# A change to a kernel

A Trainium2 kernel in raw Bass. Each change is traced through the code before it is run; then its result is given, and at the end why.

## The inputs

From the reference program:

~~~python
kernel_name = 'mk_macaron_d1_jaxref_r8_fdc018'
_drawn_inputs = setup_inputs
def setup_inputs(seed: int=0):
    np.random.seed(seed)
    _w = jnp.asarray
    def _L0_attn_setup():
        import jax, jax.numpy as jnp
        import numpy as np
        D_MODEL = 256
        N_HEADS = 16
        HEAD_DIM = D_MODEL // N_HEADS
        key = jax.random.key(seed)
        ks = jax.random.split(key, 5)
        b, l, d = (2, 256, D_MODEL)
        x = jax.random.normal(ks[0], (b, l, d), dtype=jnp.float32)
        s_qkv = 1.0 / np.sqrt(d)
        W_qkv = jax.random.uniform(ks[1], (3 * d, d), dtype=jnp.float32, minval=-s_qkv, maxval=s_qkv)
        b_qkv = jax.random.uniform(ks[2], (3 * d,), dtype=jnp.float32, minval=-s_qkv, maxval=s_qkv)
        W_out = jax.random.uniform(ks[3], (d, d), dtype=jnp.float32, minval=-s_qkv, maxval=s_qkv)
        b_out = jax.random.uniform(ks[4], (d,), dtype=jnp.float32, minval=-s_qkv, maxval=s_qkv)
        return {'x': x, 'W_qkv': W_qkv, 'b_qkv': b_qkv, 'W_out': W_out, 'b_out': b_out}
    _L0_attn_in = _L0_attn_setup()
    def _L0_ffn_setup():
        import jax, jax.numpy as jnp
        import numpy as np
        HIDDEN = 256
        N_EXPERTS = 8
        N_SHARED = 2
        TOP_K = 2
        MOE_FF = 176
        SHARED_FF = N_SHARED * MOE_FF
        SCALE = 2.5
        BATCH, SEQ = (2, 128)
        key = jax.random.key(seed)
        ks = jax.random.split(key, 8)
        s = 0.02
        return {'hidden_states': jax.random.normal(ks[0], (BATCH, SEQ, HIDDEN), jnp.float32), 'gate_w': jax.random.normal(ks[1], (N_EXPERTS, HIDDEN), jnp.float32) * s, 'shared_wg': jax.random.normal(ks[2], (SHARED_FF, HIDDEN), jnp.float32) * s, 'shared_wu': jax.random.normal(ks[3], (SHARED_FF, HIDDEN), jnp.float32) * s, 'shared_wd': jax.random.normal(ks[4], (HIDDEN, SHARED_FF), jnp.float32) * s, 'exp_wg': jax.random.normal(ks[5], (N_EXPERTS, MOE_FF, HIDDEN), jnp.float32) * s, 'exp_wu': jax.random.normal(ks[6], (N_EXPERTS, MOE_FF, HIDDEN), jnp.float32) * s, 'exp_wd': jax.random.normal(ks[7], (N_EXPERTS, HIDDEN, MOE_FF), jnp.float32) * s}
    _L0_ffn_in = _L0_ffn_setup()
    _d = {'L0_attn_x': _L0_attn_in['x'], 'L0_attn_W_qkv': _L0_attn_in['W_qkv'], 'L0_attn_b_qkv': _L0_attn_in['b_qkv'], 'L0_attn_W_out': _L0_attn_in['W_out'], 'L0_attn_b_out': _L0_attn_in['b_out'], 'L0_ffn_gate_w': _L0_ffn_in['gate_w'], 'L0_ffn_shared_wg': _L0_ffn_in['shared_wg'], 'L0_ffn_shared_wu': _L0_ffn_in['shared_wu'], 'L0_ffn_shared_wd': _L0_ffn_in['shared_wd'], 'L0_ffn_exp_wg': _L0_ffn_in['exp_wg'], 'L0_ffn_exp_wu': _L0_ffn_in['exp_wu'], 'L0_ffn_exp_wd': _L0_ffn_in['exp_wd']}
    _x0 = _d['L0_attn_x']
    _d['L0_attn_x'] = jax.random.normal(jax.random.fold_in(jax.random.key(seed), 1), (4, 1024, 256), dtype=_x0.dtype)
    del _x0
    return _d
def setup_inputs(seed=0):
    import zlib
    import numpy as np
    out = dict(_drawn_inputs(seed))
    spreads = {}
    factors = {'L0_ffn_shared_wg': 2.873,
     'L0_ffn_shared_wu': 2.839,
     'L0_ffn_shared_wd': 2.84,
     'L0_ffn_gate_w': 3.099,
     'L0_ffn_exp_wg': 2.689}
    for name, (base, spread) in spreads.items():
        noise = np.random.default_rng([zlib.crc32(name.encode()), seed]).standard_normal(out[name].shape)
        drawn = base * np.exp(spread * noise) if base else spread * noise
        out[name] = jnp.asarray(drawn.astype(out[name].dtype))
    for name, factor in factors.items():
        out[name] = (out[name] * factor).astype(out[name].dtype)
    return out
~~~

## The kernel

This version passes the check below. Parts that the changes do not touch are left out, as marked.

~~~python
from contextlib import ExitStack
import concourse.bass as bass
from concourse import mybir
ALU = mybir.AluOpType
ACT = mybir.ActivationFunctionType
AX = mybir.AxisListType
F32 = mybir.dt.float32
F32R = mybir.dt.float32r
BF16 = mybir.dt.bfloat16
I32 = mybir.dt.int32
U32 = mybir.dt.uint32
ds = bass.ds
P = 128
# ... lines 14 to 25 left out
def since(n, k):
    return not isinstance(n, int) or n >= k
# ... lines 28 to 36 left out
    def sem(name):
        made.append(nc.alloc_semaphore(f"{tag}_{name}"))
        return made[-1]
    stack.callback(clear)
    return sem
class Shapes:
    def __init__(self, x, w_up, w_down, gate):
        self.B, self.L, self.D = x.shape
        self.T = self.B * self.L
# ... lines 46 to 53 left out
        self.HD = 16
        self.HEADS = self.D // self.HD
        self.G = self.HEADS // 4
        assert self.NS == 2 and self.NC == 2 and 0 < self.TAIL < P and self.NT % 4 == 0 and self.NJ % 4 == 0
def feed_forward(nc, tag, S, X, ST, MV, ident, w_up, w_down, w_shared, gate, xn_dram, y_dram, out_dram):
    D, NT, NU, NS, FF, E, NJ, TAIL = S.D, S.NT, S.NU, S.NS, S.FF, S.E, S.NJ, S.TAIL
    NG = NT * TOP_K
    with ExitStack() as ctx:
        def sb(name, shape, dt=F32):
            return ctx.enter_context(nc.sbuf_tensor(f"{tag}_{name}", shape, dt))
# ... lines 64 to 74 left out
        X2 = X[:, :, :].rearrange("p t d -> p (t d)")
# ... lines 76 to 78 left out
        with ExitStack() as c1:
            sem = semaphores(nc, c1, f"{tag}1")
            def sb1(name, shape, dt=F32):
                return c1.enter_context(nc.sbuf_tensor(f"{tag}1_{name}", shape, dt))
            def ps1(name, shape):
                return c1.enter_context(nc.psum_tensor(f"{tag}1_{name}", shape, F32))
# ... lines 85 to 99 left out
            SC = sb1("SC", [P, NT, E])
# ... lines 101 to 135 left out
            CH = NG // 8
# ... lines 137 to 164 left out
            rows = sem("rows")
# ... lines 166 to 182 left out
            def _(sp):
                sp.dma_start(GW[:, :, :], gate.rearrange("(c p) e -> p c e", p=P)).then_inc(gate_in, 16)
                def load_unit(u):
# ... lines 186 to 190 left out
                    for at, rows, dst in down_parts(u):
                        src = w_shared[at:at + rows, :] if u < NS else w_down[u - NS, at:at + rows, :]
                        sp.dma_start(stageD[0:rows, b, dst, :], src).then_inc(raw_in[b], 16)
# ... lines 194 to 200 left out
            def _(pool):
# ... lines 202 to 209 left out
                for u in range(NU):
# ... lines 211 to 213 left out
                    wu = slice(u * 2 * FF, (u + 1) * 2 * FF)
                    pool.wait_ge(weights_hi, hi_target(u))
                    nc.gpsimd.tensor_tensor(WUl[:, :, wu], up, WUh[:, :, wu].bitcast(F32), ALU.subtract)
                    for _, rows, slot in down_parts(u):
                        if u < NS:
                            chunk = 2 if slot == 1 else u
                            hi, lo = WSh[0:rows, chunk, :], WSl[0:rows, chunk, :]
                        else:
                            wd = slice((u - NS) * D, (u - NS + 1) * D)
                            hi, lo = WDh[slot][:, wd], WDl[slot][:, wd]
                        last = nc.gpsimd.tensor_tensor(lo, stageD[0:rows, b, slot, :], hi.bitcast(F32), ALU.subtract)
# ... lines 225 to 235 left out
            def _(act):
# ... lines 237 to 245 left out
                def weights_high(u, b):
# ... lines 247 to 251 left out
                    for _, rows, slot in down_parts(u if shared else NS):
                        if shared:
                            hi = WSh[0:rows, 2 if slot == 1 else u, :]
                        else:
                            hi = WDh[slot][:, ds((u - NS) * D, D)]
                        nc.scalar.activation(hi, stageD[0:rows, b, slot, :], ACT.Copy).then_inc(weights_hi, 1)
# ... lines 258 to 288 left out
            def _(dve):
# ... lines 290 to 336 left out
                src = SC
                wide = [P, NT, E]
                for k in range(TOP_K):
                    link(nc.vector.tensor_reduce(M12[:, k, :], src[:, :, :], AX.X, ALU.max))
                    link(nc.vector.tensor_tensor(EQ[:, :, :], src[:, :, :],
                                                 M12[:, k, :].unsqueeze(2).to_broadcast(wide), ALU.is_equal))
                    link(nc.vector.tensor_tensor(PR[:, :, :], EQ[:, :, :],
                                                 prio[:, :].unsqueeze(1).to_broadcast(wide), ALU.mult))
                    link(nc.vector.tensor_reduce(PMAX[:, :], PR[:, :, :], AX.X, ALU.max))
                    link(nc.vector.tensor_tensor(OH[:, k, :, :], PR[:, :, :],
                                                 PMAX[:, :].unsqueeze(2).to_broadcast(wide), ALU.is_equal))
                    if k == 0:
                        link(nc.vector.scalar_tensor_tensor(SC2[:, :, :], OH[:, 0, :, :], -4.0, SC[:, :, :],
                                                            ALU.mult, ALU.add))
                        src = SC2
# ... lines 352 to 377 left out
                for k in range(TOP_K):
                    link(nc.vector.tensor_tensor(EQ[:, :, :], OH[:, k, :, :],
                                                 SLOT[:, :, :].rearrange("p e t -> p t e"), ALU.mult))
                    link(nc.vector.tensor_reduce(SL[:, k, :], EQ[:, :, :], AX.X, ALU.add))
# ... lines 382 to 392 left out
                link(nc.vector.tensor_reduce(UF[:, :], GE[:, :, :], AX.X, ALU.add))
                link(nc.vector.tensor_scalar(unit_i[:, :], UF[:, :], float(E - 1), float(NS), ALU.min, ALU.add))
                for n in range(8):
                    if n >= 2:
                        dve.wait_ge(tok_done, n - 1)
                    part = slice(n * CH, (n + 1) * CH)
                    nc.vector.tensor_tensor(EQT[:, n % 2, :, :],
                                            row_f[:, 0:NJ].unsqueeze(1).to_broadcast([P, CH, NJ]),
                                            TF[:, part].unsqueeze(2).to_broadcast([P, CH, NJ]),
                                            ALU.is_equal).then_inc(onehot, 1)
                    nc.vector.tensor_tensor(RSEL[:, n % 2, :, :],
                                            row_f[:, :].unsqueeze(1).to_broadcast([P, CH, P]),
                                            RF[:, part].unsqueeze(2).to_broadcast([P, CH, P]),
                                            ALU.is_equal).then_inc(rows, 1)
# ... lines 407 to 411 left out
            def _(pe):
# ... lines 413 to 449 left out
                for n in range(8):
                    pe.wait_ge(rows, n + 1)
# ... lines 452 to 459 left out
        shared_stage(nc, tag, S, X, ST, MV, RSTD, W12, slots_u, ident, WUh, WUl, WSh, WSl, y_dram, out_dram)
def split_passes(n_chunks):
    return [(c, a, b) for c in range(n_chunks) for a, b in ((0, 0), (0, 1), (1, 0))]
def expert_stage(nc, tag, S, ident, WUh, WUl, WDh, WDl, tok_u, unit_i, xn_dram, y_dram):
    D, FF, NU, NS, NJ, TAIL = S.D, S.FF, S.NU, S.NS, S.NJ, S.TAIL
    with ExitStack() as c2:
        def sb(name, shape, dt=F32):
            return c2.enter_context(nc.sbuf_tensor(f"{tag}2_{name}", shape, dt))
        def ps(name):
            return [c2.enter_context(nc.psum_tensor(f"{tag}2_{name}{i}", [P, 512], F32)) for i in range(2)]
        sem = semaphores(nc, c2, f"{tag}2")
# ... lines 471 to 564 left out
        def _(pe):
# ... lines 566 to 599 left out
            def down(j, k, turn=0):
# ... lines 601 to 605 left out
                for i, (c, a, b) in enumerate(plan):
                    rows = P if c == 0 else TAIL
                    last = nc.tensor.matmul(ps_y[k % 2][:, 0:D], hs[a][0:rows, k % 2, c * P:(c + 1) * P],
# ... lines 609 to 628 left out
def shared_stage(nc, tag, S, X, ST, MV, RSTD, W12, slots_u, ident, WUh, WUl, WSh, WSl, y_dram, out_dram):
    D, FF, NT, NS = S.D, S.FF, S.NT, S.NS
    HC = 3
    HF = NS * FF
    with ExitStack() as c3:
        def sb(name, shape, dt=F32):
            return c3.enter_context(nc.sbuf_tensor(f"{tag}3_{name}", shape, dt))
        def ps(name):
            return [c3.enter_context(nc.psum_tensor(f"{tag}3_{name}{i}", [P, 512], F32)) for i in range(2)]
        sem = semaphores(nc, c3, f"{tag}3")
# ... lines 639 to 646 left out
        X2 = X[:, :, :].rearrange("p t d -> p (t d)")
# ... lines 648 to 777 left out
        def _(pe):
# ... lines 779 to 803 left out
            def down(t, k):
# ... lines 805 to 808 left out
                for i, (c, a, b) in enumerate(plan):
                    rows = min(P, HF - c * P)
                    last = nc.tensor.matmul(ps_y[k % 2][:, 0:D], hs[a][0:rows, k % 2, c * P:(c + 1) * P],
                                            W_down[b][0:rows, c, :], start=i == 0, stop=i == len(plan) - 1)
# ... lines 813 to 827 left out
def attention(nc, S, X, ST, MV, ident, w_qkv, b_qk, b_v, w_out, b_out):
    with ExitStack() as ctx:
        V = ctx.enter_context(nc.sbuf_tensor("V", [P, S.NT, S.HEADS, S.HD + 1], F32))
        qk_dram = nc.dram_tensor("qk_scratch", (S.B, S.G, 2, P, S.L), F32, kind="Internal").ap()
        x_dram = nc.dram_tensor("x_scratch", (S.T, S.D), F32, kind="Internal").ap()
        project_stage(nc, S, X, ST, MV, ident, w_qkv, b_qk, b_v, V, qk_dram, x_dram)
        softmax_stage(nc, S, ident, V, X, qk_dram)
        output_stage(nc, S, X, ST, ident, w_out, b_out, x_dram)
def project_stage(nc, S, X, ST, MV, ident, w_qkv, b_qk, b_v, V, qk_dram, x_dram):
    D, NT, HD, HEADS, G, L = S.D, S.NT, S.HD, S.HEADS, S.G, S.L
    GF = D // G
    W = 4 * P
    assert G == 4
    NW = S.T // W
    with ExitStack() as c:
        def sb(name, shape, dt=F32):
            return c.enter_context(nc.sbuf_tensor(f"p_{name}", shape, dt))
        def ps(name, n=2):
            return [c.enter_context(nc.psum_tensor(f"p_{name}{i}", [P, 512], F32)) for i in range(n)]
        sem = semaphores(nc, c, "p")
# ... lines 848 to 850 left out
        BQK = sb("BQK", [P, G])
# ... lines 852 to 854 left out
        xs = [sb("xh", [P, 2, 2, W], F32R), sb("xl", [P, 2, 2, W], F32R)]
        QKh = sb("QKh", [P, G, W], F32R)
        QKl = sb("QKl", [P, G, W], F32R)
        ps_x, ps_qk, ps_v = ps("ps_x"), ps("ps_qk"), ps("ps_v")
        X2 = X[:, :, :].rearrange("p t d -> p (t d)")
# ... lines 860 to 864 left out
        ones = sem("ones")
# ... lines 866 to 876 left out
        qk_out = [sem(f"qk_out{i}") for i in range(G)]
# ... lines 878 to 881 left out
        def _(sp):
# ... lines 883 to 886 left out
            sp.dma_start(x_dram.rearrange("(t p) d -> p t d", p=P), X[:, :, :]).then_inc(x_out, 16)
            for n in range(NW * G):
                w, g = n // G, n % G
                cols = slice(w % 2 * W, (w % 2 + 1) * W)
                sp.wait_ge(qkh_done, n + 1)
                sp.dma_start(qk_dram[w // 2, g, 0, :, cols], QKh[:, g, :].bitcast(F32)).then_inc(qk_out[g], 16)
                sp.wait_ge(qkl_done, n + 1)
                sp.dma_start(qk_dram[w // 2, g, 1, :, cols], QKl[:, g, :].bitcast(F32)).then_inc(qk_out[g], 16)
            for i in range(G):
# ... lines 896 to 898 left out
        def _(pool):
            nc.gpsimd.memset(V[:, :, :, HD:HD + 1], 1.0).then_inc(ones, 1)
# ... lines 901 to 904 left out
        def _(act):
# ... lines 906 to 919 left out
            for w, k in steps(act, NW, 2):
                for g in range(G):
                    if until(w, 1, NW):
                        x_high(w + 1, 1 - k, g)
                    act.wait_ge(qk_done, G * w + g + 1)
# ... lines 925 to 929 left out
        def _(dve):
# ... lines 931 to 938 left out
            nc.vector.tensor_scalar(RSTD[:, :], MV[:, :, 1], EPS, None, ALU.add).then_inc(rstd_in, 1)
            dve.wait_ge(rstd_out, 1)
            link(nc.vector.reciprocal(RSTD[:, :], RSTD[:, :]))
            dve.wait_ge(weights_in, 48)
            dve.wait_ge(ones, 1)
            def normalise(w, i):
                if since(w, 1):
                    dve.wait_ge(xT_done, 4 * w + i - 3)
                t = 4 * w + i
                nc.vector.tensor_scalar(XN[:, i, :], X2[:, ds(t * D, D)], MV2[:, ds(2 * t, 1)],
                                        RSTD[:, ds(t, 1)], ALU.subtract, ALU.mult).then_inc(xn_ready, 1)
            def x_low(w, k, i):
                dve.wait_ge(xh_done, 4 * w + i + 1)
                nc.vector.tensor_tensor(xs[1][:, k, :, i * P:(i + 1) * P],
                                        ps_x[i % 2][:, 0:D].rearrange("p (c n) -> p c n", c=2),
                                        xs[0][:, k, :, i * P:(i + 1) * P].bitcast(F32),
                                        ALU.subtract).then_inc(xl_done, 1)
            for i in range(4):
                normalise(0, i)
            dve.wait_ge(weights_hi, 2)
            nc.vector.tensor_tensor(Wl[:, 0, :], WR[:, 0, :], Wh[:, 0, :].bitcast(F32),
                                    ALU.subtract).then_inc(weights, 1)
            for i in range(4):
                x_low(0, 0, i)
            normalise(1, 0)
            for w, k in steps(dve, NW, 2):
                for g in range(G):
                    if g + 1 < G and until(w, 1, NW):
                        normalise(w + 1, g + 1)
                    if g + 1 == G and until(w, 2, NW):
                        normalise(w + 2, 0)
                    if until(w, 1, NW):
                        x_low(w + 1, 1 - k, g)
                    dve.wait_ge(qkh_done, G * w + g + 1)
                    nc.vector.scalar_tensor_tensor(QKl[:, g, :], ps_qk[g % 2][:, :], BQK[:, g:g + 1],
                                                   QKh[:, g, :].bitcast(F32), ALU.add,
                                                   ALU.subtract).then_inc(qkl_done, 1)
                    t = 4 * w + g
                    dve.wait_ge(v_done, t + 1)
                    nc.vector.tensor_tensor(
                        V2[:, ds(t * (HEADS * (HD + 1)), HEADS * (HD + 1))]
                        .rearrange("p (h e) -> p h e", h=HEADS)[:, :, 0:HD],
                        ps_v[g % 2][:, 0:D].rearrange("p (h e) -> p h e", h=HEADS),
                        BV[:, :].rearrange("p (h e) -> p h e", h=HEADS), ALU.add).then_inc(v_copied, 1)
        @block.tensor
        def _(pe):
            Ws = (Wh, Wl)
            def transpose_x(w, i):
                pe.wait_ge(xn_ready, 4 * w + i + 1)
                if i >= 2 or since(w, 1):
                    pe.wait_ge(xl_done, 4 * w + i - 1)
                for c in range(2):
                    last = nc.tensor.transpose(ps_x[i % 2][:, c * P:(c + 1) * P],
                                               XN[:, i, c * P:(c + 1) * P], ident[:, :])
                last.then_inc(xT_done, 1)
            for i in range(4):
                transpose_x(0, i)
            pe.wait_ge(weights, 2)
            for w, k in steps(pe, NW, 2):
                pe.wait_ge(xl_done, 4 * w + 4)
                for g in range(G):
                    if until(w, 1, NW):
                        transpose_x(w + 1, g)
                    if g >= 2 or since(w, 1):
                        pe.wait_ge(qkl_done, G * w + g - 1)
                    for i, (c, a, b) in enumerate(split_passes(2)):
                        wt = Ws[a][:, c, 2 * g * GF:2 * (g + 1) * GF]
                        last = nc.tensor.matmul(ps_qk[g % 2][:, :], wt, xs[b][:, k, c, :], start=i == 0, stop=i == 5)
                    last.then_inc(qk_done, 1)
                    if g >= 2 or since(w, 1):
                        pe.wait_ge(v_copied, 4 * w + g - 1)
                    for i, (c, a, b) in enumerate(split_passes(2)):
                        last = nc.tensor.matmul(ps_v[g % 2][:, 0:D], xs[a][:, k, c, g * P:(g + 1) * P],
                                                Ws[b][:, c, 2 * D:3 * D], start=i == 0, stop=i == 5)
                    last.then_inc(v_done, 1)
def softmax_stage(nc, S, ident, V, ATT, qk_dram):
    D, NT, HD, HEADS, G, L = S.D, S.NT, S.HD, S.HEADS, S.G, S.L
    NG = S.B * G
    NQ = L // P
    W = 512
# ... lines 1019 to 1027 stand in the diff
    NB = len(B_STEPS)
    DIAGONAL = [n for n, (hf, i) in enumerate(B_STEPS) if i >= 4 * hf]
    A_UNITS = []
# ... lines 1031 to 1045 stand in the diff
    b_cost = [GH * (min(W, (hf + 1) * W - i * P)) for hf, i in B_STEPS]
    A_BESIDE = [[] for _ in B_STEPS]
    gone = 0
    for one in beside:
        step = next(n for n in range(NB) if gone * sum(b_cost) < sum(b_cost[:n + 1]) * sum(a_cost))
        A_BESIDE[step].append(one)
# ... lines 1052 to 1059 stand in the diff
            return c.enter_context(nc.sbuf_tensor(f"s_{name}", shape, dt))
        def ps(name, shape):
            return c.enter_context(nc.psum_tensor(f"s_{name}", shape, F32))
# ... lines 1063 to 1073 stand in the diff
        OS = sb("OS", [P, W])
        RC = sb("RC", [P, 4, GH])
        identb = sb("identb", [P, P], BF16)
        zero_b = sb("zero_b", [P, GH, P], BF16)
        neg = sb("neg", [P, GH, P], BF16)
        ps_a = [ps(f"ps_a{i}", [P, W]) for i in range(RING)]
        ps_b = [ps(f"ps_b{i}", [P, W]) for i in range(RING)]
        ps_o = ps("ps_o", [P, W])
        ps_t = ps("ps_t", [P, W])
        ATT2 = ATT[:, :, :].rearrange("p t d -> p (t d)")
# ... lines 1084 to 1101 stand in the diff
        o_copied = sem("o_copied")
        oT_done = sem("oT_done")
        recip = sem("recip")
        att_done = sem("att_done")
        block = c.enter_context(nc.Block())
        def turn(g, k, back):
            return g - back, (k - back) % 4
        @block.sync
        def _(sp):
            def load(g):
                k = g % 4
# ... lines 1113 to 1137 stand in the diff
                if g + 1 < NG:
                    place_max(g + 1)
                if g + 4 < NG:
                    load(g + 4)
        @block.gpsimd
        def _(pool):
            nc.gpsimd.memset(zero_b[:, :, :], 0.0).then_inc(consts, 1)
            pool.wait_ge(consts, 1)
# ... lines 1146 to 1153 stand in the diff
                batch = V2[:, ds(g // G * NQ, NQ), g % G * GH * V1:(g % G + 1) * GH * V1]
                nc.gpsimd.tensor_copy(VG[g % 4][:, :, :], batch).then_inc(values, 1)
            for g in range(3):
                prepare(g)
            for g in range(NG):
                k = g % 4
                for n in range(NB):
                    if n in DIAGONAL:
                        for pair in range(2):
                            u = 2 * n + pair
                            pool.wait_ge(exp_done, GH * NB * g + 2 * u + 2)
                            tile = PR[:, u % SLOTS, :, 0:P]
                            nc.gpsimd.affine_select(out=tile, in_=tile, compare_op=ALU.is_ge, fill=0.0, base=0,
                                                    pattern=[[0, 2], [1, P]], channel_multiplier=-1)\
                                .then_inc(masked, 1)
                    if n == 3 and until(g, 3, NG):
                        prepare(g + 3)
        @block.scalar
        def _(act):
            def max_high(g, k):
                act.wait_ge(maxT_done, g + 1)
                if since(g, 1):
                    p, pk = turn(g, k, 1)
                    act.wait_ge(max_rows[pk], PLACE * (quarter(p, pk) + 1))
                nc.scalar.activation(NMh[:, :], ps_t[0:GH * NQ, 0:P], ACT.Copy).then_inc(maxh_done, 1)
            def copy_output(g, hf):
                act.wait_ge(pv_done, NB * g + (4 if hf == 0 else NB))
                if hf == 1 or since(g, 1):
                    act.wait_ge(oT_done, 2 * g + hf)
                nc.scalar.activation(OS[:, :], ps_o[:, :], ACT.Copy).then_inc(o_copied, 1)
            max_high(0, 0)
            for g, k in steps(act, NG, 4):
                for n, (hf, i) in enumerate(B_STEPS):
# ... lines 1187 to 1193 stand in the diff
                                             scale=SCALE).then_inc(exp_done, 1)
                    if n == 4:
                        copy_output(g, 0)
                    if n == MAX_T and until(g, 1, NG):
                        max_high(g + 1, (k + 1) % 4)
# ... lines 1199 to 1227 stand in the diff
                nc.vector.tensor_tensor(NMl[:, :], ps_t[0:GH * NQ, 0:P], NMh[:, :].bitcast(F32),
                                        ALU.subtract).then_inc(maxl_done, 1)
            def normalise(g, k, hf):
                turned = ps_t[:, :].rearrange("p (j h r) -> p j h r", j=4, h=GH)
                dve.wait_ge(oT_done, 2 * g + hf + 1)
                if hf == 1 or since(g, 1):
                    dve.wait_ge(att_done, 2 * g + hf)
                nc.vector.reciprocal(RC[:, :, :], turned[:, :, :, HD]).then_inc(recip, 1)
                dve.wait_ge(recip, 2 * g + hf + 1)
                half_rows = ATT2[:, ds((quarter(g, k) * NQ + 4 * hf) * D, 4 * D)].rearrange("p (j d) -> p j d", j=4)
                nc.vector.tensor_tensor(
                    half_rows[:, :, k * GF:(k + 1) * GF].rearrange("p j (h e) -> p j h e", h=GH),
                    turned[:, :, :, 0:HD], RC[:, :, :].unsqueeze(3).to_broadcast([P, 4, GH, HD]),
                    ALU.mult).then_inc(att_done, 1)
            a_units(0, range(NA))
            combine(0)
            max_low(0)
            a_units(1, range(AHEAD))
            for g, k in steps(dve, NG, 4):
                for n in range(NB):
                    for groups, v in A_BESIDE[n]:
                        if until(g, groups, NG):
                            a_units(g + groups, [v])
                            if v == NA - 1:
                                combine(g + 1)
                    if n == 1 and since(g, 1):
                        normalise(*turn(g, k, 1), 1)
                    if n == MAX_T - 1:
                        normalise(g, k, 0)
                    if n == MAX_T and until(g, 1, NG):
                        max_low(g + 1)
            normalise(NG - 1, 3, 1)
        @block.tensor
# ... lines 1261 to 1298 stand in the diff
                if n == 0:
                    pe.wait_ge(values, g + 1)
                if i == 0 and (n > 0 or since(g, 1)):
                    pe.wait_ge(o_copied, 2 * g + hf)
                pe.wait_ge(exp_done, GH * NB * g + GH * (n + 1))
                if n in DIAGONAL:
                    pe.wait_ge(masked, 2 * len(DIAGONAL) * g + 2 * DIAGONAL.index(n) + 2)
                for h in range(GH):
                    last = nc.tensor.matmul(ps_o[32 * h:32 * h + V1, lo:W], VG[k][:, i, h * V1:(h + 1) * V1],
                                            PR[:, (2 * n + h // 2) % SLOTS, h % 2, 0:W - lo],
                                            start=i == 0, stop=i == 4 * hf + 3, skip_group_check=True)
                last.then_inc(pv_done, 1)
            def turn_output(g, hf):
                pe.wait_ge(o_copied, 2 * g + hf + 1)
                if hf == 1:
                    if until(g, 1, NG):
                        pe.wait_ge(maxl_done, g + 2)
                    else:
                        pe.wait_ge(att_done, 2 * g + 1)
                elif since(g, 1):
                    pe.wait_ge(att_done, 2 * g)
                else:
                    pe.wait_ge(maxl_done, 1)
                for j in range(4):
                    last = nc.tensor.transpose(ps_t[:, j * P:(j + 1) * P], OS[:, j * P:(j + 1) * P], ident[:, :])
                last.then_inc(oT_done, 1)
            pe.wait_ge(consts, 3)
            pe.wait_ge(presets, 1)
            a_units(0, 0, range(NA))
            turn_max(0)
            a_units(1, 1, range(AHEAD))
# ... lines 1330 to 1338 stand in the diff
                                turn_output(g - 1, 1)
                            if n == MAX_T - 1:
# ... lines 1341 to 1347 stand in the diff
                pv_step(g, k, NB - 1)
            turn_output(NG - 1, 1)
def output_stage(nc, S, X, ST, ident, w_out, b_out, x_dram):
    D, NT = S.D, S.NT
    with ExitStack() as c:
        def sb(name, shape, dt=F32):
            return c.enter_context(nc.sbuf_tensor(f"o_{name}", shape, dt))
        def ps(name):
            return [c.enter_context(nc.psum_tensor(f"o_{name}{i}", [P, 512], F32)) for i in range(4)]
        sem = semaphores(nc, c, "o")
        WR = sb("WR", [P, 2, D])
        Ws = [sb("Wh", [P, 2, D], F32R), sb("Wl", [P, 2, D], F32R)]
        BO = sb("BO", [P, D])
        AT = sb("AT", [P, 4, D])
        xs = [sb("ah", [P, 4, D], F32R), sb("al", [P, 4, D], F32R)]
        ST2 = ST[:, :, :].rearrange("p t s -> p (t s)")
        ps_x, ps_y = ps("ps_x"), ps("ps_y")
        X2 = X[:, :, :].rearrange("p t d -> p (t d)")
        XI = sb("XI", [P, NT, D])
        XI2 = XI[:, :, :].rearrange("p t d -> p (t d)")
        x_tiles = x_dram.rearrange("(t p) d -> p t d", p=P)
        NW = NT // 4
        x_in = [sem(f"x_in{i}") for i in range(NW)]
        weights_in = sem("weights_in")
        weights = sem("weights")
        row_ready = sem("row_ready")
        biased = sem("biased")
        xT_done = sem("xT_done")
        xh_done = sem("xh_done")
        xl_done = sem("xl_done")
        y_done = sem("y_done")
        x_done = sem("x_done")
        stats = sem("stats")
        block = c.enter_context(nc.Block())
        @block.sync
        def _(sp):
            sp.dma_start(WR[:, :, :], w_out.rearrange("(c p) f -> p c f", p=P)).then_inc(weights_in, 16)
            sp.dma_start(BO[:, :], b_out.rearrange("(a f) -> a f", a=1).to_broadcast([P, D])).then_inc(weights_in, 16)
            for w in range(NW):
                tiles = slice(4 * w, 4 * w + 4)
                sp.dma_start(XI[:, tiles, :], x_tiles[:, tiles, :]).then_inc(x_in[w], 16)
        @block.gpsimd
        def _(pool):
            pool.wait_ge(weights_in, 32)
            for w in range(NW):
                pool.wait_ge(x_in[w], 16)
                tiles = XI[:, 4 * w:4 * w + 4, :]
                nc.gpsimd.tensor_tensor(tiles, tiles, BO[:, :].unsqueeze(1).to_broadcast([P, 4, D]),
                                        ALU.add).then_inc(biased, 1)
        @block.scalar
        def _(act):
            def fix_rows(t, k):
                if since(t, 4):
                    act.wait_ge(xT_done, t - 3)
                nc.scalar.activation(AT[:, k, :], X2[:, ds(t * D, D)], ACT.Copy).then_inc(row_ready, 1)
            def x_high(t, k):
                act.wait_ge(xT_done, t + 1)
                if since(t, 4):
                    act.wait_ge(y_done, t - 3)
                nc.scalar.activation(xs[0][:, k, :], ps_x[k][:, 0:D], ACT.Copy).then_inc(xh_done, 1)
            for t in range(3):
                fix_rows(t, t)
            x_high(0, 0)
            for t, k in steps(act, NT, 4):
                if until(t, 3, NT):
                    fix_rows(t + 3, (k + 3) % 4)
                if until(t, 1, NT):
                    x_high(t + 1, (k + 1) % 4)
        @block.vector
        def _(dve):
            dve.wait_ge(weights_in, 32)
            nc.vector.tensor_copy(Ws[0][:, :, :], WR[:, :, :]).then_inc(weights, 1)
            dve.wait_ge(weights, 1)
            nc.vector.tensor_tensor(Ws[1][:, :, :], WR[:, :, :], Ws[0][:, :, :].bitcast(F32),
                                    ALU.subtract).then_inc(weights, 1)
            def x_low(t, k):
                dve.wait_ge(xh_done, t + 1)
                nc.vector.tensor_tensor(xs[1][:, k, :], ps_x[k][:, 0:D], xs[0][:, k, :].bitcast(F32),
                                        ALU.subtract).then_inc(xl_done, 1)
            def statistics(t):
# ... lines 1428 to 1463 left out
def macaron(nc, x, w_up, w_down, w_shared, gate, w_qkv, b_qk, b_v, w_out, b_out, out):
    S = Shapes(x, w_up, w_down, gate)
    x_rows = x.rearrange("b l d -> (b l) d")
    out_rows = out.rearrange("b l d -> (b l) d")
    with ExitStack() as ctx:
        xn_dram = nc.dram_tensor("xn_scratch", (S.T, S.D), F32, kind="Internal").ap()
        y_dram = nc.dram_tensor("y_scratch", (S.NJ * P, S.D), F32, kind="Internal").ap()
        X = ctx.enter_context(nc.sbuf_tensor("X", [P, S.NT, S.D], F32))
# ... lines 1472 to 1477 left out
        def tiles(n):
            return slice(n * S.NT // 4, (n + 1) * S.NT // 4)
        ident_done = nc.alloc_semaphore("ident_done")
        with nc.Block() as block:
            @block.sync
            def _(sp):
                for n in range(4):
                    sp.dma_start(X[:, tiles(n), :], x_tiles[:, tiles(n), :]).then_inc(x_in[n], 16)
            @block.vector
            def _(dve):
                for n in range(4):
                    dve.wait_ge(x_in[n], 16)
                    for t in range(S.NT)[tiles(n)]:
                        last = nc.vector.bn_stats(ST[:, t, :], X[:, t, :])
# ... lines 1492 to 1500 left out
        feed_forward(nc, "f1", S, X, ST, MV, ident, w_up, w_down, w_shared, gate, xn_dram, y_dram, None)
        attention(nc, S, X, ST, MV, ident, w_qkv, b_qk, b_v, w_out, b_out)
        feed_forward(nc, "f2", S, X, ST, MV, ident, w_up, w_down, w_shared, gate, xn_dram, y_dram, out_rows)
# ... lines 1504 to 1536 left out
~~~

## The check

Each version is built for the chip and then run in the instruction-level simulator with its race detector on. The run must end, and the outputs must be finite and agree with the reference within bounds. A version can fail by a data race, a semaphore race, a deadlock, NaN or inf, wrong values, a read of memory that it has not written, or a refusal by the build. The simulator fills memory that was never written with NaN and refuses most reads of bytes that still belong to an earlier tile.

## Change 1, to the kernel above

~~~diff
--- before.py
+++ after.py
@@ -1019,9 +1019,9 @@
     GH = HEADS // G
     GF = D // G
     V1 = HD + 1
-    PH = 2 * HD
-    R = 3 * PH
+    R = 3 * HD
     RM = R + 2
+    TILE = P // 2
     SCALE = float(HD) ** -0.5
     NEG = -1e30
     B_STEPS = [(hf, i) for hf in range(2) for i in range(4 * hf + 4)]
@@ -1031,15 +1031,15 @@
     for i in range(NQ):
         for s in range(1 + i // 4):
             keys = min((i + 1) * P - s * W, W)
-            wide = W // keys
-            starts = range(0, GH, wide)
-            A_UNITS += [(i, s, h, min(wide, GH - h), keys) for h in starts]
+            wide = min(W // keys, 2)
+            A_UNITS += [(i, s, hp, wide, keys) for hp in range(0, 2, wide)]
     RING = 3
     while len(A_UNITS) % RING:
         at = max(n for n, unit in enumerate(A_UNITS) if unit[3] > 1)
         i, s, h, heads, keys = A_UNITS[at]
         A_UNITS[at:at + 1] = [(i, s, h, 1, keys), (i, s, h + 1, heads - 1, keys)]
     NA = len(A_UNITS)
+    NA2 = 2 * NA
     a_cost = [heads * keys + 64 for _, _, _, heads, keys in A_UNITS]
     AHEAD = next(v for v in range(NA) if sum(a_cost[:v]) * 3 >= sum(a_cost))
     beside = [(1, v) for v in range(AHEAD, NA)] + [(2, v) for v in range(AHEAD)]
@@ -1052,8 +1052,8 @@
         gone += a_cost[one[1]]
     MAX_T = 1 + max(n for n in range(NB) if (1, NA - 1) in A_BESIDE[n])
     SLOTS = 6
-    LOAD = 9 * 16
-    PLACE = 2 * 16
+    LOAD = 12 * 16
+    PLACE = 4 * 16
     assert GH == 4 and D // G == 64 and GH * NB % RING == 0 and NB * 2 % SLOTS == 0 and MAX_T < NB
     with ExitStack() as c:
         def sb(name, shape, dt=F32):
@@ -1063,11 +1063,11 @@
         sem = semaphores(nc, c, "s")
         def ring(name, n):
             return [sem(f"{name}{i}") for i in range(n)]
-        QO = [sb(f"QO{i}", [P, GH, L], F32R) for i in range(4)]
+        QO = [sb(f"QO{i}", [P, 2, L], F32R) for i in range(4)]
         KO = [sb(f"KO{i}", [P, 2, L], F32R) for i in range(4)]
         VG = [sb(f"VG{i}", [P, NQ, GH * V1]) for i in range(4)]
         PR = sb("PR", [P, SLOTS, 2, W])
-        MX = sb("MX", [P, GH, NQ, 2])
+        MX = sb("MX", [P, 2, 2, NQ, 2])
         NM = sb("NM", [P, GH * NQ])
         NMh = sb("NMh", [GH * NQ, P], F32R)
         NMl = sb("NMl", [GH * NQ, P], F32R)
@@ -1084,18 +1084,17 @@
         V2 = V[:, :, :, :].rearrange("p t h e -> p t (h e)")
         consts = sem("consts")
         presets = sem("presets")
-        zeros = ring("zeros", 2)
         ones = sem("ones")
         values = sem("values")
         operands = ring("operands", 4)
-        a_done = sem("a_done")
+        a_done = ring("a_done", 2)
         a_read = sem("a_read")
         max_ready = sem("max_ready")
         maxT_done = sem("maxT_done")
         maxh_done = sem("maxh_done")
         maxl_done = sem("maxl_done")
         max_rows = ring("max_rows", 4)
-        b_done = sem("b_done")
+        b_done = ring("b_done", 2)
         exp_done = sem("exp_done")
         masked = sem("masked")
         pv_done = sem("pv_done")
@@ -1113,25 +1112,23 @@
                 if g >= 4:
                     sp.wait_ge(pv_done, NB * (g - 3))
                 for part, (q, kk) in enumerate(((0, 0), (0, 1), (1, 0))):
-                    at = part * PH
-                    keys = qk_dram[g // G, g % G, kk, GF:2 * GF, :].rearrange("(r c) l -> r c l", c=2)
-                    sp.dma_start(KO[k][at:at + PH, :, :].bitcast(F32), keys).then_inc(operands[k], 16)
-                    for hp in range(2):
-                        rows = slice(at + hp * HD, at + (hp + 1) * HD)
-                        queries = qk_dram[g // G, g % G, q, hp * PH:(hp + 1) * PH, :]\
-                            .rearrange("(r c) l -> r c l", c=2)
-                        sp.dma_start(QO[k][rows, 2 * hp:2 * hp + 2, :].bitcast(F32), queries)\
-                            .then_inc(operands[k], 16)
+                    for c in range(2):
+                        rows = slice(c * TILE + part * HD, c * TILE + (part + 1) * HD)
+                        keys = qk_dram[g // G, g % G, kk, GF:2 * GF, :].rearrange("(h e c) l -> c e h l", h=2, c=2)
+                        sp.dma_start(KO[k][rows, :, :].bitcast(F32), keys[c]).then_inc(operands[k], 16)
+                        queries = qk_dram[g // G, g % G, q, 0:GF, :].rearrange("(h e c) l -> c e h l", h=2, c=2)
+                        sp.dma_start(QO[k][rows, :, :].bitcast(F32), queries[c]).then_inc(operands[k], 16)
             def place_max(g):
                 k = g % 4
                 sp.wait_ge(maxh_done, g + 1)
                 sp.wait_ge(maxl_done, g + 1)
                 for r, src in enumerate((NMh, NMl)):
-                    sp.dma_start(QO[k][R + r:R + r + 1, :, :].bitcast(F32), src[:, :].bitcast(F32))\
-                        .then_inc(max_rows[k], 16)
+                    for c in range(2):
+                        row = c * TILE + R + r
+                        sp.dma_start(QO[k][row:row + 1, :, :].bitcast(F32),
+                                     src[c * 2 * NQ:(c + 1) * 2 * NQ, :].bitcast(F32)).then_inc(max_rows[k], 16)
             for g in range(4):
-                sp.wait_ge(zeros[g % 2], g // 2 + 1)
-                sp.wait_ge(ones, g + 1)
+                sp.wait_ge(ones, 2 * g + 2)
                 load(g)
             place_max(0)
             for g in range(NG):
@@ -1146,8 +1143,6 @@
             nc.gpsimd.affine_select(out=neg[:, :, :], in_=zero_b[:, :, :], compare_op=ALU.is_ge, fill=NEG, base=0,
                                     pattern=[[0, GH], [-1, P]], channel_multiplier=1).then_inc(consts, 1)
             nc.gpsimd.tensor_copy(identb[:, :], ident[:, :]).then_inc(consts, 1)
-            for k in (1, 3):
-                nc.gpsimd.memset(QO[k][0:RM, :, :].bitcast(F32), 0.0).then_inc(zeros[1], 1)
             def prepare(g):
                 if g >= 4:
                     pool.wait_ge(pv_done, NB * (g - 3))
@@ -1187,7 +1182,7 @@
                     lo = max(0, i * P - hf * W)
                     for h in range(GH):
                         u = GH * n + h
-                        act.wait_ge(b_done, GH * NB * g + u + 1)
+                        act.wait_ge(b_done[u % 2], GH // 2 * NB * g + u // 2 + 1)
                         if h == 0 and (n >= SLOTS // 2 or since(g, 1)):
                             act.wait_ge(pv_done, NB * g + n + 1 - SLOTS // 2)
                         nc.scalar.activation(PR[:, u // 2 % SLOTS, u % 2, 0:W - lo], ps_b[u % RING][:, lo:W], ACT.Exp,
@@ -1199,29 +1194,28 @@
                 copy_output(g, 1)
         @block.vector
         def _(dve):
-            nc.vector.memset(QO[0][0:RM, :, :].bitcast(F32), 0.0).then_inc(zeros[0], 1)
-            nc.vector.memset(KO[0][R:RM, :, :].bitcast(F32), 1.0).then_inc(ones, 1)
+            for k in range(4):
+                for c in range(2):
+                    rows = slice(c * TILE + 32, (c + 1) * TILE)
+                    nc.vector.memset(KO[k][rows, :, :].bitcast(F32), 1.0).then_inc(ones, 1)
             nc.vector.memset(ps_o[:, :], 0.0)
-            nc.vector.memset(MX[:, :, :, :], -3e38).then_inc(presets, 1)
-            nc.vector.memset(KO[1][R:RM, :, :].bitcast(F32), 1.0).then_inc(ones, 1)
-            nc.vector.memset(QO[2][0:RM, :, :].bitcast(F32), 0.0).then_inc(zeros[0], 1)
-            for k in (2, 3):
-                nc.vector.memset(KO[k][R:RM, :, :].bitcast(F32), 1.0).then_inc(ones, 1)
+            nc.vector.memset(MX[:, :, :, :, :], -3e38).then_inc(presets, 1)
             dve.wait_ge(presets, 1)
             def a_units(g, units):
                 for v in units:
-                    i, s, h, heads, keys = A_UNITS[v]
+                    i, s, hp, heads, keys = A_UNITS[v]
                     if v == 0 and since(g, 1):
                         dve.wait_ge(max_ready, g)
-                    dve.wait_ge(a_done, NA * g + v + 1)
-                    nc.vector.tensor_reduce(MX[:, h:h + heads, i, s],
-                                            ps_a[v % RING][:, 0:heads * keys].rearrange("p (h n) -> p h n", h=heads),
-                                            AX.X, ALU.max).then_inc(a_read, 1)
+                    for c in range(2):
+                        dve.wait_ge(a_done[c], NA * g + v + 1)
+                        scores = ps_a[(2 * v + c) % RING][:, 0:heads * keys].rearrange("p (h n) -> p h n", h=heads)
+                        nc.vector.tensor_reduce(MX[:, c, hp:hp + heads, i, s], scores, AX.X,
+                                                ALU.max).then_inc(a_read, 1)
             def combine(g):
-                dve.wait_ge(a_read, NA * (g + 1))
+                dve.wait_ge(a_read, NA2 * (g + 1))
                 if since(g, 1):
                     dve.wait_ge(maxT_done, g)
-                nc.vector.tensor_reduce(NM[:, :].rearrange("p (h i) -> p h i", h=GH), MX[:, :, :, :], AX.X,
+                nc.vector.tensor_reduce(NM[:, :], MX[:, :, :, :, :].rearrange("p c h i s -> p (c h i) s"), AX.X,
                                         ALU.max, negate=True).then_inc(max_ready, 1)
             def max_low(g):
                 dve.wait_ge(maxh_done, g + 1)
@@ -1261,38 +1255,46 @@
         def _(pe):
             def a_units(g, k, units):
                 for v in units:
-                    i, s, h0, heads, keys = A_UNITS[v]
+                    i, s, hp0, heads, keys = A_UNITS[v]
                     diagonal = s == i // 4
+                    banks = [ps_a[(2 * v + c) % RING] for c in range(2)]
                     if v == 0:
                         pe.wait_ge(operands[k], LOAD * (quarter(g, k) + 1))
-                    if v >= RING or since(g, 1):
-                        pe.wait_ge(a_read, NA * g + v + 1 - RING)
+                    if v >= 1 or since(g, 1):
+                        pe.wait_ge(a_read, NA2 * g + 2 * v + 2 - RING)
                     if diagonal:
-                        scores = ps_a[v % RING][:, 0:heads * keys].rearrange("p (h n) -> p h n", h=heads)
-                        nc.tensor.matmul(scores[:, :, keys - P:keys], identb[:, :], neg[:, 0:heads, :],
-                                         start=True, stop=False, skip_group_check=True)
-                    for h in range(h0, h0 + heads):
-                        at = (h - h0) * keys
-                        last = nc.tensor.matmul(ps_a[v % RING][:, at:at + keys], QO[k][0:R, h, i * P:(i + 1) * P],
-                                                KO[k][0:R, h % 2, s * W:s * W + keys], start=not diagonal,
-                                                stop=True, skip_group_check=True)
-                    last.then_inc(a_done, 1)
+                        for c in range(2):
+                            scores = banks[c][:, 0:heads * keys].rearrange("p (h n) -> p h n", h=heads)
+                            nc.tensor.matmul(scores[:, :, keys - P:keys], identb[:, :], neg[:, 0:heads, :],
+                                             start=True, stop=False, skip_group_check=True)
+                    for hp in range(hp0, hp0 + heads):
+                        at = (hp - hp0) * keys
+                        for c in range(2):
+                            rows = slice(c * TILE, c * TILE + R)
+                            last = nc.tensor.matmul(banks[c][:, at:at + keys], QO[k][rows, hp, i * P:(i + 1) * P],
+                                                    KO[k][rows, hp, s * W:s * W + keys], start=not diagonal,
+                                                    stop=True, skip_group_check=True)
+                            if hp == hp0 + heads - 1:
+                                last.then_inc(a_done[c], 1)
             def turn_max(g):
                 pe.wait_ge(max_ready, g + 1)
                 if since(g, 1):
                     pe.wait_ge(att_done, 2 * g - 1)
                 nc.tensor.transpose(ps_t[0:GH * NQ, 0:P], NM[:, :], ident[:, :]).then_inc(maxT_done, 1)
-            def b_unit(g, k, n, h):
+            def b_pair(g, k, n, hp):
                 hf, i = B_STEPS[n]
                 lo = max(0, i * P - hf * W)
-                u = GH * n + h
+                u = GH * n + 2 * hp
                 if u == 0:
                     pe.wait_ge(operands[k], LOAD * (quarter(g, k) + 1))
                     pe.wait_ge(max_rows[k], PLACE * (quarter(g, k) + 1))
-                if u >= RING or since(g, 1):
-                    pe.wait_ge(exp_done, GH * NB * g + u + 1 - RING)
-                nc.tensor.matmul(ps_b[u % RING][:, lo:W], KO[k][0:RM, h % 2, i * P:(i + 1) * P],
-                                 QO[k][0:RM, h, hf * W + lo:(hf + 1) * W], start=True, stop=True).then_inc(b_done, 1)
+                if u >= 2 or since(g, 1):
+                    pe.wait_ge(exp_done, GH * NB * g + u + 2 - RING)
+                for c in range(2):
+                    rows = slice(c * TILE, c * TILE + RM)
+                    nc.tensor.matmul(ps_b[(u + c) % RING][:, lo:W], KO[k][rows, hp, i * P:(i + 1) * P],
+                                     QO[k][rows, hp, hf * W + lo:(hf + 1) * W],
+                                     start=True, stop=True).then_inc(b_done[c], 1)
             def pv_step(g, k, n):
                 hf, i = B_STEPS[n]
                 lo = max(0, i * P - hf * W)
@@ -1330,9 +1332,9 @@
             for g, k in steps(pe, NG, 4):
                 for n in range(NB):
                     turns = list(A_BESIDE[n])
-                    for h in range(GH):
-                        b_unit(g, k, n, h)
-                        if h == GH - 1:
+                    for hp in range(2):
+                        b_pair(g, k, n, hp)
+                        if hp == 1:
                             if n >= 1:
                                 pv_step(g, k, n - 1)
                             if n == 1 and since(g, 1):
@@ -1341,7 +1343,7 @@
                                 turn_output(g, 0)
                             if n == MAX_T and until(g, 1, NG):
                                 turn_max(g + 1)
-                        for _ in range(-(-len(turns) // (GH - h))):
+                        for _ in range(-(-len(turns) // (2 - hp))):
                             groups, v = turns.pop(0)
                             if until(g, groups, NG):
                                 a_units(g + groups, (k + groups) % 4, [v])
~~~

### Trace

1. The diff, in order.
 - Constants: `R` becomes 48, `RM` 50, `TILE` 64, `NA2 = 2 * NA`, `LOAD` 12*16, `PLACE` 4*16. `PH` goes. `A_UNITS` now holds pairs of heads.
 - Buffers: `QO` shrinks to `[P, 2, L]` and `MX` becomes `[P, 2, 2, NQ, 2]`.
 - Semaphores: `zeros` goes, while `a_done` and `b_done` become rings of two.
 - SP: `load`, `place_max` and the wait on `ones`.
 - Pool: two `QO` memsets go.
 - ACT: the wait on `b_done`.
 - DVE: preset memsets, `a_units`, `combine`.
 - PE: `a_units`, `b_pair`, and the distribution of turns.

2. Head layout. Old: head `2*hp+c` took features 32hp+2r+c, with keys at free slot `h % 2` and rows hp*16+r, and zeros in the other rows of `QO`. New: `"(h e c) l -> c e h l", h=2, c=2` over 64 rows gives e=16 and feature 32h+2e+c, placed at partitions 64c+16*part+e, free slot h. Query and key use the same map. Each product therefore contracts 16 features for three parts, 48 rows, with no zero block needed. The parts (0,0),(0,1),(1,0) are unchanged. Source `keys[c]` is [16,2,1024], the destination shape. Dim 0 alone steps partitions. Values agree.

3. Are all rows written before being read? A reads rows 64c..64c+47, all loaded. B reads through 64c+49. In `KO`, rows 48 and 49 are ones from `slice(c * TILE + 32, (c + 1) * TILE)`, that is 32..63 and 96..127. In `QO`, rows 48 and 49 come from `place_max`. B waits on both `operands` and `max_rows`. The memset also covers rows 32..47, which part 2 of the load overwrites. SP waits `ones >= 2*g+2`, and the memsets of `KO[g]` are increments 2g+1 and 2g+2 on the FIFO vector queue, so the load follows both. The removed `zeros` wait had no other purpose, since nothing now presets `QO`.

4. DMA counts. `load`: 3 parts × 2 c × 2 = 12, matching `LOAD`. `place_max`: 2 × 2 = 4, matching `PLACE`; `max_high` reuses `PLACE`, so `NMh` is rewritten only after all four. Waits are for full multiples of a load. The next load on operand slot k waits `pv_done` for group g-4, which follows that group's B matmuls. Its A matmuls precede `turn_max` through `a_done`, `a_read`, `max_ready`. No early overwrite.

5. Max rows. `MX` flattens as (c, hp, i), so `NM` column is 16c+8hp+i. After the transpose, source rows 16c..16c+15 are [16,128], that is hp, then i, then query: the order of a `QO` row [1,2,1024]. Element counts are 2048 on both sides. The `max_low` and `max_high` code needs only 32 rows in total, still `GH*NQ`.

6. A units. For i=0..3: keys 128,256,384,512 give 1,1,2,2 units. For i=4..7, s=0 gives 8 and s=1 gives 6. The sum is 20. The loop splits the last two-head unit (i=5, s=1) into two, giving NA=21, NA2=42, divisible by 3, so the ring continues across groups. Two-head widths are at most 512. Off-diagonal units always have 512 keys and one pair, so `start=True` clears nothing needed.

7. Schedule. Costs total 10560; the first seven sum to 3520, so AHEAD=7. B costs total 18432. The unit v=20 starts with gone=6464, above step 6's 6453.3 and below step 7's 7626.7, so it lands at n=7, MAX_T=8, below 12. The `MAX_T < NB` assertion holds, and `GH * NB % RING` is 48 % 3 = 0.

8. A-bank ring. Unit v, side c uses bank (2v+c)%3. The older readers of its two banks are indices 2v-3 and 2v-2, so 2v-1 reads are needed, and `NA2 * g + 2 * v + 2 - RING` is 42g+2v-1. v=0, g=0 waits for nothing and uses fresh banks 0 and 1. v=1 waits 1 and uses banks 2 and 0. v=0, g=1 waits 41, covering index 40, the last user of bank 1. Correct. DVE waits `a_done[c] >= 21g+v+1`, and the last matmul of each c increments once.

9. Do two row tiles hit one bank? The Trainium skill's PSUM page warns that writes from different row tiles to one bank collide. Within a unit, c=0 and c=1 use different banks. When c changes on a bank, as bank 0 from v=0,c=0 to v=1,c=1, the `a_read` wait separates them through a reader. The `neg` matmul is full height, so it shares rows with each tile, and no other row tile has the bank open. It clears bits over the bank and writes the diagonal columns; then `start=False` adds there and overwrites elsewhere. Both c's negs come before either product, in separate banks.

10. Are the operands legal? Stationary and moving both begin at partition 0 or 64, with K of 48 or 50 inside 64 rows; the TensorE page allows starts at 0/32/64/96. Output is 128 partitions by at most 512 fp32, one bank. Memset starts of 32 and 96 with 32 partitions keep inside a quadrant. `scores` for DVE is [P, heads, keys], reduced into [P, heads].

11. B ring. Pair u and u+1 need older index u-2 read, count u-1; the code waits 48g+u+2-3. u=2 waits 1, u=46 waits 45, and g=1, u=0 waits 47. ACT waits `b_done[u % 2] >= 24g + u//2 + 1`: u=0 and 1 need 1, u=47 needs 24. Each c has 24 increments per group. Head order in `PR` is 2hp+c = h, matching `VG`.

12. Deadlock? n=7 on PE: pair 0, v=20, next v=0, pair 1, `pv_step(6)`, `turn_output(g,0)`, v=1. DVE: v=20, `combine(g+1)`, v=0, v=1, then `normalise(g,0)`. The transpose waits only `o_copied` from n=4 and an older `att_done` (for g=0, `maxl_done` 1 instead), so v=1 follows. `combine` waits `a_read` 42(g+2), just reached. At n=8, `turn_max` waits `max_ready` and `att_done` 2g+1, both already on the DVE queue before v=2 and v=3 of that step, and PE's v=2 precedes it with v=3 after. DVE reaches `max_low` after v=3, and PE does not wait on it there. At n=1: v=10, `turn_output(g-1,1)`, v=11, and DVE's `normalise` follows v=11. No cycle. Turns: ceil(len/2), then all the rest, so none is dropped.

13. `for c in range(2)` sits only inside engine functions and their helpers, so the outer `c` ExitStack is not rebound. `PH` and `zeros` have no printed use left. `QO` shrinks, so space is no concern.

14. No fault was found. The riskiest access is the pair of row tiles writing a three-bank ring; `pe.wait_ge(a_read, NA2 * g + 2 * v + 2 - RING)` and its `exp_done` twin close it, with one completion semaphore per tile. Remaining doubt is how the detector orders full-height against half-height matmuls, which the Trainium skill does not fully say. The forecast is a pass.

Verdict before the run: it passes the check (chance of passing: 82 in 100).

### Result

The version passed the check. It also gave the right result on a Trainium2 chip.

## Why change 1 passed

A near version failed with a data race:

~~~text
PsumBankConflict: PSUM bank conflict (core 0): PE WRITE(s_ps_a0) and the earlier PE WRITE(s_ps_a0) both use PSUM bank 0, partitions 0-31, and nothing orders them: the earlier instruction is PE instruction #2631 and engine PE is only synchronized with PE instructions through #2626. PSUM collision: two Tensor Engine matmuls from different row tiles (stationary operands at SBUF partitions 0 and 64, tiling mode 64x128) write the same PSUM bank quadrant (partitions 0-127 and 0-127) without ordering. The PE array runs different row tiles of one tiling mode concurrently; on trn2 this is NRT error 1004 (PSUM_COLLISION) at 4 or more fp32 columns per matmul and silently wrong sums at 1-2 columns.
[cut]
~~~

From that version to this one (the hunks that bear on the fault; 6 others are left out):

~~~diff
--- before.py
+++ after.py
@@ -1261,5 +1261,5 @@
                     if v == 0:
                         pe.wait_ge(operands[k], LOAD * (quarter(g, k) + 1))
-                    if v >= 2 or since(g, 1):
+                    if v >= 1 or since(g, 1):
                         pe.wait_ge(a_read, NA2 * g + 2 * v + 2 - RING)
                     if diagonal:
~~~

The riskiest place is the three-bank ring `ps_a[(2 * v + c) % RING]`, written by row tiles at partitions 0 and 64. Unit v=0 with c=0 writes `ps_a0`. Unit v=1 with c=1 is index 3 and returns to `ps_a0`, now from the other row tile.

The line that orders the two is `if v >= 1 or since(g, 1):` with `pe.wait_ge(a_read, NA2 * g + 2 * v + 2 - RING)`. For g=0, v=1 it waits for 1, the vector engine's read of index 0. That read itself waited for `a_done[0]`, so the earlier matmul has finished.

The near version had `v >= 2`, so v=1 of the first group skipped this wait. Its message names `s_ps_a0`, bank 0, and stationary operands at partitions 0 and 64. The pair is likely v=0, c=0 and v=1, c=1, since later units and groups do wait.

The deciding rule is in the message and on the Trainium skill's PSUM page: matmuls from different row tiles of one tiling mode may not write one bank quadrant without ordering. Program order on the tensor queue is not enough. The near version on a chip: not run.

The trace in hindsight. The forecast was right. Steps 8 and 9 decided it: step 8 found that "v=1 waits 1 and uses banks 2 and 0", and step 9 tied that wait to the change of row tile on bank 0. That is exactly the wait the near version lacked.



The recounts hold: 21 units, costs 10560 and 18432, `AHEAD` 7, `MAX_T` 8, and waits of 1, 41, 45 and 47. Step 14 left open how the detector orders full-height `neg` matmuls against half-height ones; the simulator accepted this version's order, and the chip run gave the right result.

To carry over. When matmuls are split into row tiles that share a small ring of PSUM banks, find the first trip on which a bank passes to the other row tile, and check that the guard on the wait already includes it.
